# A change to a kernel

A Trainium2 kernel in raw Bass. Each change is traced through the code before it is run; then its result is given, and at the end why.

## The inputs

From the reference program:

~~~python
kernel_name = 'mk_decoder_postln_d1_seqx_r8_82f4a5'
~~~

The reference program's inputs, by name, type and shape:

~~~text
x: float32 [16, 64, 512]
ctx_4096: float32 [16, 64, 512]
pos_BxS2: int32 [16, 64]
mask_BxSxS2_ik0: int32 [16, 64, 64]
L0_attn_Wq: float32 [512, 512]
L0_attn_Wk: float32 [512, 128]
L0_attn_Wv: float32 [512, 128]
L0_attn_Wo: float32 [512, 512]
L0_xattn_Wq: float32 [512, 4096]
L0_xattn_Wk: float32 [512, 1024]
L0_xattn_Wv: float32 [512, 1024]
L0_xattn_Wo: float32 [4096, 512]
L0_ffn_weight: float32 [512, 512]
L0_ffn_bias: float32 [512]
L0_ffn_centroids: float32 [64, 512]
L0_ffn_assignments: int32 [512]
~~~

## The kernel

This version passes the check below. Parts that the changes do not touch are left out, as marked.

~~~python
from contextlib import ExitStack
import concourse.bass as bass
from concourse import mybir
F32 = mybir.dt.float32
F32R = mybir.dt.float32r
I32 = mybir.dt.int32
ALU = mybir.AluOpType
ACT = mybir.ActivationFunctionType
AX = mybir.AxisListType
P = 128
B, S, E = 16, 64, 512
T = B * S // P
EC = E // P
# ... lines 14 to 17 left out
H2, G2, D2 = 32, 8, 128
HG = H2 // G2
SCALE2 = 1.0 / D2 ** 0.5
NEG2 = -1e9 * D2 ** 0.5
UN = 4
U = G2 * UN
NC = 64
# ... lines 25 to 31 left out
def decoder_layer(nc, x, ctx_in, pos, mask, w1q, w1k, w1v, w1o, w2q, w2k, w2v, w2o,
                  fw, fbias, fcent, fassign, c_ident, c_causal, c_rope1, c_rope2, out):
    stack = ExitStack()
    with stack:
        def sb(name, n, dt=F32, p=P):
            return stack.enter_context(nc.sbuf_tensor(name, [p, n], dt))
        def sem(name):
            return stack.enter_context(nc.semaphore(name))
        arena_r = sb("arena_r", 8192 + 25088, F32R)
        arena_f = sb("arena_f", 5120 + 4096 + 1024 + 6784)
        ident = sb("ident", P)
# ... lines 43 to 47 left out
        class Carver:
            def __init__(self, arena, at):
                self.arena, self.at = arena, at
            def take(self, n):
                v = self.arena[:, self.at:self.at + n]
                self.at += n
                return v
        def parts(carver, n):
            return [carver.take(n), carver.take(n)]
        def cut(ap, **kw):
            names = list(kw)
            return ap.rearrange(f"p ({' '.join(names)}) -> p {' '.join(names)}", **kw)
# ... lines 60 to 63 left out
        raw = f.take(5120)
        res = cut(f.take(T * E), t=T, n=E)
        cs = cut(f.take(T * P), t=T, n=P)
        f1, f2, f3 = (Carver(arena_f, f.at) for _ in range(3))
# ... lines 68 to 77 left out
        x_st = f1.take(E)
        t1q, t2q = f1.take(E), f1.take(E)
        t1k, t2k = f1.take(KV1), f1.take(KV1)
        v_raw = f1.take(KV1)
        v_st = cut(f1.take(2 * G1 * D1), b=2, j=4, x=2 * D1)
        sc1 = [f1.take(512), f1.take(512)]
        p1 = [f1.take(512) for _ in range(4)]
        x1n = f1.take(E)
        w1_raw = cut(raw[:, 0:EC * (E + 2 * KV1)], c=EC, n=E + 2 * KV1)
        w1out_raw = cut(raw[:, EC * (E + 2 * KV1):5120], c=HG, n=E)
        r3.at = r2.at
        w2q_s = [cut(v, c=EC, j=2, f=2, n=P) for v in parts(r2, EC * HG * D2)]
        w2kv_s = [cut(v, c=EC, n=2 * D2) for v in parts(r2, EC * 2 * D2)]
        w2o_s = [cut(v, h=HG, n=E) for v in parts(r2, HG * E)]
        qT2 = [cut(v, j=2, b=4, h=2, q=S) for v in parts(r2, HG * 2 * P)]
        cT = [cut(v, c=EC, n=B * S) for v in parts(r2, EC * B * S)]
        kT2 = cut(r2.take(4 * P), i=2, n=2 * P)
        v2 = [[cut(v, i=2, n=D2) for v in parts(r2, 2 * D2)] for _ in range(2)]
        pT2 = [cut(v, i=2, n=2 * P) for v in parts(r2, 4 * P)]
        at2 = [cut(v, h=HG, n=2 * P) for v in parts(r2, HG * 2 * P)]
        u1q, u2q = (cut(f2.take(1024), f=2, j=2, n=2 * P) for _ in range(2))
# ... lines 99 to 107 stand in the diff
        fwT = [cut(v, c=EC, n=E) for v in parts(r3, EC * E)]
        fcT = [cut(v, c=EC, n=NC) for v in parts(r3, EC * NC)]
        masked = [f3.take(E), f3.take(E)]
        fw_raw = cut(raw[:, 0:2048], c=EC, n=E)
        fc_raw = raw[0:NC, 2048:2560]
        bias_b = raw[:, 2560:3072]
        onehot = raw[0:NC, 3072:3584]
        row_sel = raw[:, 3584:4096]
        dots_T = [m[0:NC, :] for m in masked]
        assign_f = raw[0:NC, 4096:4608]
        dots = raw[:, 4608:5120]
# ... lines 119 to 133 left out
        banks = [psum(f"bank{i}")[:] for i in range(4)]
        s_banks = psum("s_bank", 1024)[:]
        banks += [s_banks[:, 0:512], s_banks[:, 512:1024]]
        banks += [psum(f"bank{i}")[:] for i in (6, 7)]
        s_pairs = cut(s_banks, x=8, i=2, k=S)
        cluster_hit = sb("cluster_hit", P, F32)
        ones = sb("ones", P)
        d_w1q, d_w1kv = [sem(f"d_w1q{c}") for c in range(EC)], sem("d_w1kv")
        d_ident, d_w1o, d_x, d_const, d_res = sem("d_ident"), sem("d_w1o"), sem("d_x"), sem("d_const"), sem("d_res")
        d_pos, d_cs = sem("d_pos"), sem("d_cs")
        d_mask, d_ctx, d_v = sem("d_mask"), [sem("d_ctx0"), sem("d_ctx1")], sem("d_v")
        d_w2q, d_w2kv, d_w2o = sem("d_w2q"), sem("d_w2kv"), sem("d_w2o")
        d_fw, d_fc, d_out = sem("d_fw"), sem("d_fc"), sem("d_out")
        s_w1h, s_w1l, s_init, s_dinit = sem("s_w1h"), sem("s_w1l"), sem("s_init"), sem("s_dinit")
        s_w1oh, s_w1ol = sem("s_w1oh"), sem("s_w1ol")
        s_gate = sem("s_gate")
        s_xT, s_xh, s_xl = sem("s_xT"), sem("s_xh"), sem("s_xl")
        s_q, s_kv = sem("s_q"), sem("s_kv")
        s_rq, s_rk, s_qs, s_ks = sem("s_rq"), sem("s_rk"), sem("s_qs"), sem("s_ks")
        s_qh, s_ql, s_kh, s_kl = sem("s_qh"), sem("s_ql"), sem("s_kh"), sem("s_kl")
        s_vr, s_vh, s_vl = sem("s_vr"), sem("s_vh"), sem("s_vl")
        s_qk, s_qke = sem("s_qk"), sem("s_qke")
        s_s, s_cp, s_mx, s_sub = sem("s_s"), sem("s_cp"), sem("s_mx"), sem("s_sub")
        s_ex, s_sum, s_rc, s_pn = sem("s_ex"), sem("s_sum"), sem("s_rc"), sem("s_pn")
        s_pt, s_ph, s_pl = sem("s_pt"), sem("s_ph"), sem("s_pl")
        s_pv, s_ah, s_al, s_wo = sem("s_pv"), sem("s_ah"), sem("s_al"), sem("s_wo")
# ... lines 160 to 166 stand in the diff
        c_q, c_kv, c_rq, c_rk, c_qs, c_ks = (sem(n) for n in ("c_q", "c_kv", "c_rq", "c_rk", "c_qs", "c_ks"))
        c_vh, c_vl, c_kt, c_kh, c_kl, c_qh, c_ql = (
            sem(n) for n in ("c_vh", "c_vl", "c_kt", "c_kh", "c_kl", "c_qh", "c_ql"))
        c_s, c_cr, c_ad, c_cp, c_mx, c_sub, c_ex = (
            sem(n) for n in ("c_s", "c_cr", "c_ad", "c_cp", "c_mx", "c_sub", "c_ex"))
        c_sum, c_rc, c_pn, c_pt, c_ph, c_pl = (sem(n) for n in ("c_sum", "c_rc", "c_pn", "c_pt", "c_ph", "c_pl"))
        c_pv, c_ah, c_al, c_wo, c_acc = (sem(n) for n in ("c_pv", "c_ah", "c_al", "c_wo", "c_acc"))
        f_wT, f_wh, f_wl, f_st, f_var, f_pow, f_xn, f_hit = (
            sem(n) for n in ("f_wT", "f_wh", "f_wl", "f_st", "f_var", "f_pow", "f_xn", "f_hit"))
        f_sel, f_m, f_r, f_nm = sem("f_sel"), sem("f_m"), sem("f_r"), sem("f_nm")
        f_xT, f_xh, f_xl, f_dots, f_dense, f_dn = (
            sem(n) for n in ("f_xT", "f_xh", "f_xl", "f_dots", "f_dense", "f_dn"))
        f_half, f_halfc = sem("f_half"), sem("f_halfc")
        f_v, f_cnt, f_rs, f_ex, f_y, f_g = (sem(n) for n in ("f_v", "f_cnt", "f_rs", "f_ex", "f_y", "f_g"))
        PASSES = ((0, 0), (0, 1), (1, 0))
        def is_unit(u):
            return u < U if isinstance(u, int) else True
        def starts_with(u):
            return isinstance(u, int) and u == 0
        def turns_ctx(u):
            return isinstance(u, int) and u < UN
# ... lines 188 to 193 left out
        def f32(ap):
            return ap.bitcast(F32)
# ... lines 196 to 201 left out
        def _(sp):
# ... lines 203 to 208 left out
            sp.dma_start(ident[:], c_ident).then_inc(d_ident, 16)
            sp.dma_start(pos_i[:], pos).then_inc(d_pos, 16)
            for w, at in ((w1k, E), (w1v, E + KV1)):
                sp.dma_start(w1_raw[:, :, at:at + KV1], w.rearrange("(c p) n -> p c n", p=P)).then_inc(d_w1kv, 16)
            sp.dma_start(rope1[:], c_rope1).then_inc(d_const, 16)
            sp.dma_start(causal[:], c_causal).then_inc(d_const, 16)
            w1o_v = w1o.rearrange("(g h d) n -> g d h n", g=G1, h=HG)
# ... lines 216 to 222 left out
            def stage_v(t, first):
                sp.wait_ge(s_vr, t + 1)
                if not first:
# ... lines 226 to 229 left out
                                     v_raw[S * b:S * b + S].rearrange("p (j x) -> p j x", x=2 * D1)
                                     [:, :, D1 * h:D1 * h + D1]).then_inc(d_v, 16)
# ... lines 232 to 237 stand in the diff
            wq_v = w2q.rearrange("(c p) n -> p c n", p=P)
            wk_v = w2k.rearrange("(c p) n -> p c n", p=P)
            wv_v = w2v.rearrange("(c p) n -> p c n", p=P)
            def load_q(g):
                sp.dma_start(w2q_raw, wq_v[:, :, bass.ds(g * HG * D2, HG * D2)]).then_inc(d_w2q, 16)
# ... lines 243 to 245 left out
            def load_o(g):
                sp.dma_start(w2o_raw, w2o[bass.ds(g * HG * D2, HG * D2), :].rearrange("(h p) n -> p h n", p=P)
                             ).then_inc(d_w2o, 16)
# ... lines 249 to 271 stand in the diff
                    load_kv(g + 1)
                elif c == 1:
                    sp.wait_ge(c_wol, 4 * g + 4)
                    load_q(g + 1)
# ... lines 276 to 284 stand in the diff
            stage_v(T - 2, False)
# ... lines 286 to 296 stand in the diff
                for c in range(UN):
                    slot(UN * g + c, g, c)
            for u in range(U - UN, U - 2):
# ... lines 300 to 306 stand in the diff
            sp.wait_ge(c_cp, U - 2)
            sp.dma_start(assign_i, fassign.rearrange("(o n) -> o n", o=1).broadcast_to([NC, E])).then_inc(d_fc, 16)
# ... lines 309 to 314 left out
        def _(pe):
            def product(bank, lhs, rhs, chunks):
                for c in range(chunks):
                    for n, (a, b) in enumerate(PASSES):
                        mm = pe.matmul(bank, lhs(a, c), rhs(b, c), start=(c == 0 and n == 0),
                                       stop=(c == chunks - 1 and n == 2))
                return mm
            TX, BQ, BKV, TR, SB, BO = banks[0], banks[1], banks[2], banks[3:5], banks[5:7], banks[7]
            def a_stage(t):
                pe.wait_ge(d_x, 16 * (t + 1))
                for c in range(EC):
                    mm = pe.transpose(BQ[:, c * P:(c + 1) * P], x_st[:, c * P:(c + 1) * P], ident[:])
                mm.then_inc(s_xT, 1)
            def b_stage(t, first):
                pe.wait_ge(s_xl, t + 1)
                for c in range(EC):
                    if first:
                        pe.wait_ge(s_w1l, c + 1)
                    for n, (a, b) in enumerate(PASSES):
                        mm = pe.matmul(BQ[:], xt[a][:, c, :], w1[b][:, c, 0:E], start=(c == 0 and n == 0),
                                       stop=(c == EC - 1 and n == 2))
                mm.then_inc(s_q, 1)
            def kv_stage(t, first):
                if first:
                    pe.wait_ge(s_w1l, EC + 1)
# ... lines 340 to 345 stand in the diff
                    pe.wait_ge(s_pl, 4 * v + u - 1)
                pe.wait_ge(s_pn, 4 * v + u + 1)
                for i in range(4):
                    mm = pe.transpose(TR[u % 2][:, i * P:(i + 1) * P], p1[u][:, i * P:(i + 1) * P], ident[:])
                mm.then_inc(s_pt, 1)
            def pv_stage(v, half_, first):
                if half_ == 0:
                    pe.wait_ge(s_vl, v + 1)
                    if not first:
                        pe.wait_ge(s_al, v)
                pe.wait_ge(s_pl, 4 * v + 2 * half_ + 2)
                for j in range(2 * half_, 2 * half_ + 2):
                    for n, (a, k) in enumerate(PASSES):
                        for b in range(2):
                            mm = pe.matmul(BO[:, 2 * P * b:2 * P * (b + 1)], vpad[a][:, b, j * P:(j + 1) * P],
# ... lines 361 to 363 left out
                if half_ == 1:
                    mm.then_inc(s_pv, 1)
            QK = (TX, TR[0], TR[1])
            def qk_stage(t, first):
# ... lines 368 to 370 left out
                for j, (kind, n) in enumerate((("q", 0), ("q", 1), ("k", 0), ("q", 2), ("q", 3), ("k", 1))):
                    if j == 2:
                        pe.wait_ge(s_kl, t + 1)
                    if j >= 3:
                        pe.wait_ge(s_qke, 6 * t + j - 2)
                    elif j > 0 and not first:
                        pe.wait_ge(s_pl, 4 * t - 2 + j)
                    for i in range(4):
                        m = 4 * n + i
                        src = f32(stack_q[:, 2 * m:2 * m + 2, :].rearrange("p h r -> p (h r)")) \
                            if kind == "q" else f32(stack_k[:, m, :])
                        mm = pe.transpose(QK[j % 3][:, i * P:(i + 1) * P], src, ident[:])
                    mm.then_inc(s_qk, 1)
            def wo_stage(v, t, first):
                pe.wait_ge(s_al, v + 1)
                if first:
                    pe.wait_ge(s_w1ol, HG)
                if t is None:
                    pe.wait_ge(s_res, v)
                else:
                    pe.wait_ge(s_qke, 6 * t + 4)
                product(TX[:], lambda a, c: at1[a][:, c, :, :].rearrange("p b q -> p (b q)"),
                        lambda b, c: w1out[b][:, 2 * (c % 2) + c // 2, :], 4).then_inc(s_wo, 1)
            def s_stage(t, units, first):
                even, odd = units
                pe.wait_ge(s_qke, 6 * t + 3 + 3 * (even // 2))
                if even >= 2 or not first:
                    pe.wait_ge(s_cp, 4 * t + odd - 1)
                for i in range(4):
                    g = 4 * (even // 2) + i
                    for b in range(2):
                        for u in units:
                            rows = slice(S * (u % 2), S * (u % 2) + S)
                            mm = pe.matmul(SB[u % 2][:, (4 * b + i) * S:(4 * b + i + 1) * S],
                                           qT1[rows, b, 2 * g:2 * g + 2, :].rearrange("p j q -> p (j q)"),
                                           kT1[rows, g, b * S:(b + 1) * S], start=True, stop=True)
                            if i == 3 and b == 1:
                                mm.then_inc(s_s, 1)
            def x1_stage(w, i, bank=BKV):
# ... lines 410 to 413 left out
                for c in range(EC):
                    mm = pe.transpose(bank[:, c * P:(c + 1) * P], x1n[:, c * P:(c + 1) * P], ident[:])
# ... lines 416 to 424 stand in the diff
                start = not old
                b_stage(i, start)
                if old:
                    pt_stage(v, 0)
                    pt_stage(v, 1)
                if old:
                    pe.wait_ge(s_cp, 4 * i)
                kv_stage(i, start)
# ... lines 433 to 445 stand in the diff
                    pv_stage(v, 0, not oldest)
# ... lines 447 to 452 stand in the diff
            BQ2, BKV2, TR2, BS2, BO2 = banks[0:2], banks[2], banks[3], banks[4:6], banks[6:8]
            def q_proj(c, j, f):
# ... lines 455 to 472 left out
            def ctx_turn(t):
                pe.wait_ge(d_ctx[t % 2], 16 * (t // 2) + 16)
                for c in range(EC):
                    mm = pe.transpose(ctx_bank(t)[:, c * P:(c + 1) * P], ctx_st[t % 2][:, c * P:(c + 1) * P], ident[:])
                mm.then_inc(c_xT, 1)
            def p_turn(u):
                pe.wait_ge(c_pn, u + 1)
                pe.wait_ge(c_kl, u + 1)
                for i in range(2):
                    for h in range(2):
                        mm = pe.transpose(TR2[:, (2 * i + h) * P:(2 * i + h + 1) * P],
# ... lines 484 to 494 stand in the diff
                            mm = pe.matmul(BO2[s][:, 256 * i:256 * i + 256], v2[c % 2][a][rows, i, :],
                                           pT2[b][rows, i, :], start=(n == 0), stop=(n == 2))
                mm.then_inc(c_pv, 1)
# ... lines 498 to 509 stand in the diff
                                       start=(h == 0 and n == 0), stop=(h == HG - 1 and n == 2))
                mm.then_inc(c_wo, 1)
            def scores(u, first):
                pe.wait_ge(c_ql, 2 * u + 2)
                pe.wait_ge(c_kl, u + 1)
                if not first:
                    pe.wait_ge(c_ad, u)
                for h in range(2):
                    for b in range(4):
                        at = 2 * b * S
                        high, low_ = (w[:, h, b].rearrange("p h q -> p (h q)") for w in qT2)
                        pe.matmul(BS2[h][:, at:at + 2 * S], high, kT2[:, :, b * S:(b + 1) * S],
                                  start=True, stop=False, skip_group_check=True)
                        mm = pe.matmul(BS2[h][:, at + S:at + 2 * S], low_, kT2[:, 0, b * S:(b + 1) * S],
                                       start=False, stop=True, skip_group_check=True)
                mm.then_inc(c_s, 1)
            def slot(u, g, c):
                c1, g1 = (c + 1) % UN, g + (c + 1) // UN
                c2, g2 = (c + 2) % UN, g + (c + 2) // UN
                q_next, kv_next = is_unit(u + 2), is_unit(u + 1)
                first = starts_with(u)
                if turns_ctx(u + 1):
                    pe.wait_ge(c_rk, u + 1)
                    pe.wait_ge(c_vl, u + 1)
                    ctx_turn(2 * c1)
                    pe.wait_ge(c_kl, u + 1)
                    ctx_turn(2 * c1 + 1)
                if not first:
                    out_proj(u - 1, 1)
                if q_next:
                    pe.wait_ge(c_wql, 4 * g2 + 4)
                    q_pair(u + 2, c2, 0)
                if kv_next:
                    pe.wait_ge(c_wkl, 2 * g1 + 2)
                    kv_pair(u + 1, c1)
                p_turn(u)
                if q_next:
                    pe.wait_ge(c_rq, 2 * u + 4)
                    q_proj(c2, 1, 0)
                pv(u, c, first)
                if q_next:
                    q_proj(c2, 1, 1).then_inc(c_q, 1)
                if kv_next:
                    k_turn(u + 1, False)
                pe.wait_ge(c_wol, 4 * g + 4)
                out_proj(u, 0)
                if kv_next:
                    scores(u + 1, False)
# ... lines 558 to 611 left out
            WT = (banks[0], banks[1], banks[2], banks[4])
            pe.wait_ge(d_fw, 16)
            pe.wait_ge(c_rq, 2 * U)
            pe.wait_ge(c_rk, U)
            pe.wait_ge(c_vl, U)
            for c in range(EC):
                if c == 3:
                    pe.wait_ge(c_ad, U)
                for j in range(EC):
                    mm = pe.transpose(WT[c][:, j * P:(j + 1) * P], fw_raw[:, j, c * P:(c + 1) * P], ident[:])
                mm.then_inc(f_wT, 1)
            pe.wait_ge(d_fc, 16 * 3)
            pe.wait_ge(f_wl, 1)
            for c in range(EC):
                mm = pe.transpose(banks[0][:, c * NC:(c + 1) * NC], fc_raw[:, c * P:(c + 1) * P], ident[0:NC, 0:NC])
            mm.then_inc(f_wT, 1)
            p_turn(v)
            def x3_turn(t):
                pe.wait_ge(f_xn, t + 1)
                if t < 2:
                    pe.wait_ge(f_wl, t + 2)
                else:
                    pe.wait_ge(f_xl, t - 1)
                for c in range(EC):
                    mm = pe.transpose(banks[1 + t % 2][:, c * P:(c + 1) * P], res[:, t, c * P:(c + 1) * P], ident[:])
                mm.then_inc(f_xT, 1)
            def cluster_dots(half):
                pe.wait_ge(f_wl, EC + 1)
# ... lines 640 to 642 left out
            def dots_turn(half):
                pe.wait_ge(f_halfc, half + 1)
                for t in range(4 * half, 4 * half + 4):
                    mm = pe.transpose(banks[5][:, t * NC:(t + 1) * NC], dots_T[half][:, (t % 4) * P:(t % 4 + 1) * P],
                                      ident[0:NC, 0:NC])
                mm.then_inc(f_dots, 1)
            DB = (banks[3], banks[4], banks[6], banks[7], banks[1], banks[2])
            def dense(t):
                if t >= len(DB):
                    pe.wait_ge(f_dn, t - len(DB) + 1)
                product(DB[t % len(DB)][:], lambda a, c: xT[a][:, c, t * P:(t + 1) * P],
                        lambda b, c: fwT[b][:, c, :], EC).then_inc(f_dense, 1)
            x3_turn(0)
            x3_turn(1)
            pv(v, v % UN, False)
            pe.wait_ge(c_wol, 4 * G2)
            out_proj(v, 0)
            x3_turn(2)
            out_proj(v, 1)
# ... lines 662 to 668 stand in the diff
            x3_turn(7)
            cluster_dots(0)
# ... lines 671 to 674 left out
            pe.wait_ge(c_acc, 2 * U)
# ... lines 676 to 684 left out
        def _(act):
            def copy(dst, src, done):
                act.activation(dst, src, ACT.Copy).then_inc(done, 1)
            def x_high(t):
                act.wait_ge(s_xT, t + 1)
                copy(xt[0], banks[1][:].rearrange("p (c n) -> p c n", c=EC), s_xh)
# ... lines 691 to 693 left out
            for c in range(EC):
                act.wait_ge(d_w1q[c], 16)
                copy(w1[0][:, c, 0:E], w1_raw[:, c, 0:E], s_w1h)
            act.wait_ge(d_w1kv, 32)
            copy(w1[0][:, :, E:], w1_raw[:, :, E:], s_w1h)
# ... lines 699 to 710 stand in the diff
                    act.wait_ge(s_pv, v)
                copy(pT1[0][:, :, 2 * (u // 2):2 * (u // 2) + 2, u % 2, :],
                     banks[3 + u % 2][:].rearrange("p (b j n) -> p b j n", b=2, j=2), s_ph)
            def at_high(v, first):
                act.wait_ge(s_pv, v + 1)
                if not first:
                    act.wait_ge(s_wo, v)
                copy(at1[0], banks[7][:].rearrange("p (b a q) -> p a b q", b=2, a=4), s_ah)
            def expo(v, u):
                act.wait_ge(s_sub, 4 * v + u + 1)
                act.activation(p1[u], p1[u], ACT.Exp, scale=SCALE1).then_inc(s_ex, 1)
            def tile_steps(i):
                following, old, oldest = tile_stages(i)
                v, w = i - 1, i - 2
                if old:
# ... lines 726 to 728 left out
                if old:
                    act.wait_ge(s_qk, 6 * i)
                copy(stack_q.rearrange("p h (a b d) -> p h a b d", a=2, b=2)[:, :, 0],
# ... lines 732 to 747 left out
                if old:
                    act.wait_ge(s_s, 4 * i)
                for j, kind in enumerate("qqkqqk"):
                    act.wait_ge(s_qk, 6 * i + j + 1)
                    if j == 3 and following:
                        x_high(i + 1)
                    src = banks[(0, 3, 4)[j % 3]][:].rearrange("p (g n) -> p g n", g=4)
                    if kind == "q":
                        copy(qT1[:, :, 4 * n_q:4 * n_q + 4, :].rearrange("p b j q -> p j b q"),
                             src.rearrange("p g (b q) -> p g b q", b=2), s_qke)
                        n_q += 1
                    else:
                        copy(kT1[:, 4 * n_k:4 * n_k + 4, :], src, s_qke)
# ... lines 761 to 763 left out
                    wq_high(0, 3)
# ... lines 765 to 770 stand in the diff
                    act.wait_ge(s_pv, i)
                copy(v_blocks(vpad[0]), v_st, s_vh)
                if oldest:
                    act.wait_ge(s_x1n, w + 1)
                    copy(res[:, bass.ds(w, 1), :].rearrange("p t n -> p (t n)"), x1n, s_x1c)
# ... lines 776 to 781 left out
            def x1_high(w, bank=banks[2]):
                act.wait_ge(s_x1T, w + 1)
                copy(xT[0][:, :, bass.ds(w * P, P)], bank[:].rearrange("p (c n) -> p c n", c=EC), s_x1h)
            def wq_high(g, h):
                act.wait_ge(d_w2q, 16 * (g + 1))
                copy(head_of(w2q_s[0], h), raw_head(h), c_wqh)
            def wkv_high(g, i):
                act.wait_ge(d_w2kv, 32 * (g + 1))
                copy(w2kv_s[0][:, 2 * i:2 * i + 2, :], w2kv_raw[:, 2 * i:2 * i + 2, :], c_wkh)
            def wo_high(g, h):
                act.wait_ge(d_w2o, 16 * (g + 1))
                copy(w2o_s[0][:, h, :], w2o_raw[:, h, :], c_woh)
            def ctx_high(t):
                act.wait_ge(c_xT, t + 1)
# ... lines 796 to 819 stand in the diff
            def exponents(u):
                act.wait_ge(c_sub, u + 1)
                act.activation(p2, p2, ACT.Exp, scale=SCALE2).then_inc(c_ex, 1)
            def slot(u, g, c):
                c1 = (c + 1) % UN
# ... lines 825 to 837 stand in the diff
                    else:
# ... lines 839 to 850 stand in the diff
                        wq_high(g + 1, h)
# ... lines 852 to 858 stand in the diff
            tile_steps(1)
# ... lines 860 to 868 left out
            q_high(0, 0)
            q_high(0, 1)
            act.wait_ge(s_x1n, v)
            copy(res[:, v - 1, :], x1n, s_x1c)
            v_high(0, 0)
            x1_high(v - 1, banks[7])
            k_high(0)
            act.wait_ge(s_x1n, T)
            copy(res[:, v, :], x1n, s_x1c)
            x1_high(v, banks[7])
            for u in range(UN):
                slot(u, 0, u)
            with act.Fori(1, G2 - 1) as g:
                for c in range(UN):
                    slot(UN * g + c, g, c)
            for u in range(U - UN, U - 1):
                slot(u, G2 - 1, u % UN)
            v = U - 1
            corrections(v)
            exponents(v)
            def fw_high(c):
                act.wait_ge(f_wT, c + 1)
                copy(fwT[0][:, c, :], banks[(0, 1, 2, 4)[c]][:], f_wh)
            def x3_high(t):
                act.wait_ge(f_xT, t + 1)
                copy(xT[0][:, :, t * P:(t + 1) * P], banks[1 + t % 2][:].rearrange("p (c n) -> p c n", c=EC), f_xh)
            def dots_copy(half):
                act.wait_ge(f_half, half + 1)
# ... lines 897 to 907 stand in the diff
            dots_copy(1)
# ... lines 909 to 915 left out
        def _(pool):
# ... lines 917 to 925 left out
            def gather_rope(t):
                pool.indirect_dma_start(cs[:, t, :], None, c_rope2,
# ... lines 928 to 944 left out
            def tile_steps(i):
                following, old, oldest = tile_stages(i)
# ... lines 947 to 989 left out
            def wo_low(g, h):
                pool.wait_ge(c_woh, 4 * g + h + 1)
                pool.tensor_tensor(w2o_s[1][:, h, :], w2o_raw[:, h, :], f32(w2o_s[0][:, h, :]),
                                   ALU.subtract).then_inc(c_wol, 1)
            def shift(u):
                pool.wait_ge(c_mx, u + 1)
                if not starts_with(u):
                    pool.wait_ge(c_pt, u)
                pool.tensor_tensor(cut(p2, b=8, k=S), cut(sc2, b=8, k=S), bcast(mx2, 2, S),
                                   ALU.subtract).then_inc(c_sub, 1)
            def normalise(u):
                pool.wait_ge(c_rc, u + 1)
                pool.tensor_tensor(cut(p2, b=8, k=S), cut(p2, b=8, k=S), bcast(sm2, 2, S),
                                   ALU.mult).then_inc(c_pn, 1)
            def slot(u, g, c):
                split = not (isinstance(g, int) and g == G2 - 1)
                shift(u)
                normalise(u)
                if c == 0:
                    wo_low(g, 0)
                if is_unit(u + 2):
                    sum_q(u + 2, 0)
                if c == 0:
                    wo_low(g, 1)
                if is_unit(u + 1):
                    sum_k(u + 1)
                if split and c == 1:
                    wq_low(g + 1, 0)
                if is_unit(u + 2):
                    sum_q(u + 2, 1)
                if split and c == 1:
                    wq_low(g + 1, 1)
                if split and c == 2:
                    wkv_low(g + 1, 0)
                    wkv_low(g + 1, 1)
# ... lines 1025 to 1069 left out
        def _(dve):
            def low(dst, src, high, done):
                dve.tensor_tensor(dst, src, f32(high), ALU.subtract).then_inc(done, 1)
# ... lines 1073 to 1140 left out
            def total(v, u):
                dve.wait_ge(s_ex, 4 * v + u + 1)
# ... lines 1143 to 1145 left out
            def tile_steps(i):
                following, old, oldest = tile_stages(i)
# ... lines 1148 to 1198 left out
            def ctx_low(t):
                dve.wait_ge(c_xh, t + 1)
                low(cT[1][:, :, t * P:(t + 1) * P], ctx_bank(t)[:].rearrange("p (c n) -> p c n", c=EC),
                    cT[0][:, :, t * P:(t + 1) * P], c_xl)
            def rope2_q(u, c, j):
                dve.wait_ge(c_q, 2 * u + j + 1)
                if not starts_with(u):
                    dve.wait_ge(d_qs, 64 * u)
                q = banks[j][:].rearrange("p (f n) -> p f n", f=2)
                tok = slice(2 * c * P, 2 * c * P + 2 * P)
                dve.tensor_tensor(u1q[:, :, j, :], q, bcast(cosT[:, tok], 1, 2), ALU.mult)
                dve.tensor_tensor(u2q[:, :, j, :], q, bcast(sinT[:, tok], 1, 2), ALU.mult).then_inc(c_rq, 1)
            def rope2_k(u, c, first):
                dve.wait_ge(c_kv, u + 1)
                if not first:
# ... lines 1214 to 1216 left out
                cos = bcast(cs[:, 2 * c:2 * c + 2, 0:64], 2, 2)
                sin = cs[:, 2 * c:2 * c + 2, 64:128]
                dve.tensor_tensor(t1, k, cos, ALU.mult)
                dve.scalar_tensor_tensor(t2[:, :, 0, :], k[:, :, 1, :], -1.0, sin, ALU.mult, ALU.mult)
# ... lines 1221 to 1227 stand in the diff
            def add_out(v, c, i):
                dve.wait_ge(c_wo, 2 * v + i + 1)
                y = res[:, 2 * c + i, :]
                dve.tensor_tensor(y, banks[6 + i][:], y, ALU.add).then_inc(c_acc, 1)
            def accumulate(v, c, i):
                add_out(v, c, i)
                if isinstance(v, int) and v >= U - UN:
                    dve.wait_ge(c_acc, 2 * v + i + 1)
                    stats(2 * c + i, 2 * c + i)
# ... lines 1237 to 1250 left out
            def masked_max2(u, c):
# ... lines 1252 to 1255 left out
                dve.tensor_tensor(cut(sc2, x=8, k=S), s_pairs[:, :, 0, :], cut(corr2, x=8, k=S), ALU.add).then_inc(c_ad, 1)
                dve.wait_ge(c_ad, u + 1)
# ... lines 1258 to 1262 left out
            def total2(v):
                dve.wait_ge(c_ex, v + 1)
# ... lines 1265 to 1277 stand in the diff
            def wq_low(g, h):
                dve.wait_ge(c_wqh, 4 * g + h + 1)
                low(head_of(w2q_s[1], h), raw_head(h), head_of(w2q_s[0], h), c_wql)
            def slot(u, g, c):
                c1, c2 = (c + 1) % UN, (c + 2) % UN
# ... lines 1283 to 1313 stand in the diff
                accumulate(u, c, 0)
            def values_low(u, c):
                dve.wait_ge(c_vh, u + 1)
                low(v2[c % 2][1], banks[2][:].rearrange("p (i n) -> p i n", i=2)[:, :, D2:2 * D2], v2[c % 2][0], c_vl)
# ... lines 1318 to 1326 left out
            p_low(v, 0)
            total(v, 3)
# ... lines 1329 to 1335 stand in the diff
            rope2_q(0, 0, 1)
            stats1(v - 1)
# ... lines 1338 to 1342 left out
            q2_low(0, 0)
            q2_low(0, 1)
# ... lines 1345 to 1348 left out
            values_low(0, 0)
# ... lines 1350 to 1363 left out
            for u in range(U - UN, U - 1):
                slot(u, G2 - 1, u % UN)
# ... lines 1366 to 1369 left out
            def fw_low(c):
                dve.wait_ge(f_wh, c + 1)
                low(fwT[1][:, c, :], banks[(0, 1, 2, 4)[c]][:], fwT[0][:, c, :], f_wl)
            def x3_low(t):
                dve.wait_ge(f_xh, t + 1)
                at = slice(t * P, (t + 1) * P)
                low(xT[1][:, :, at], banks[1 + t % 2][:].rearrange("p (c n) -> p c n", c=EC), xT[0][:, :, at], f_xl)
            v, c = U - 1, UN - 1
# ... lines 1378 to 1381 left out
            total2(v)
            fw_low(0)
# ... lines 1384 to 1395 stand in the diff
            x3_low(0)
            x3_low(1)
            norm_tile(4)
            norm_tile(5)
            accumulate(v, c, 0)
            x3_low(2)
            norm_tile(6)
            accumulate(v, c, 1)
# ... lines 1404 to 1412 left out
            dve.wait_ge(c_wol, 4 * G2)
# ... lines 1414 to 1502 left out
~~~

## The check

Each version is built for the chip and then run in the instruction-level simulator with its race detector on. The run must end, and the outputs must be finite and agree with the reference within bounds. A version can fail by a data race, a semaphore race, a deadlock, NaN or inf, wrong values, a read of memory that it has not written, or a refusal by the build. The simulator fills memory that was never written with NaN and refuses most reads of bytes that still belong to an earlier tile. The race detector takes semaphore waits and drains, with what follows from them, as order. Queue order serves between TensorE's matmuls and transposes, except in the row-tile case below; on another engine it does not order a compute instruction's write after an earlier compute instruction's read, whatever the distance. It also counts as data races, when nothing orders them, two engines on one PSUM bank and 32-partition quadrant, reads included; two matmuls from different row tiles of one tiling mode into one bank and quadrant; and two Pool instructions in which different Q7 cores both read or both write the same 16 partitions, the cores being counted from each operand's start partition. A wait on an engine's compute instruction covers its earlier compute instructions. Most reads of SBUF or PSUM bytes last written under another tensor's name are refused, padding included.

## Change 1, to the kernel above

~~~diff
--- before.py
+++ after.py
@@ -99,9 +99,12 @@
         u1k, u2k = f2.take(256), f2.take(256)
         p2 = f2.take(512)
         sc2, corr2 = f2.take(512), f2.take(512)
+        q_st = cut(f2.take(HG * 2 * P), j=2, b=4, h=2, q=S)
+        assert f2.at <= 17024
         f2.at = f1.at
         ctx_st = [f2.take(E), f2.take(E)]
         cosT, sinT = raw[:, 0:B * S], raw[:, B * S:2 * B * S]
+        turned = raw[:, 2048:3072]
         w2kv_raw = cut(raw[:, 2048:3072], c=EC, n=256)
         w2q_raw = cut(raw[:, 3072:5120], c=EC, n=512)
         w2o_raw = cut(raw[:, 3072:5120], h=HG, n=E)
@@ -160,7 +163,7 @@
         s_res, s_ln, s_lp, s_x1n = sem("s_res"), sem("s_ln"), sem("s_lp"), sem("s_x1n")
         s_x1c, s_x1T, s_x1h, s_x1l = sem("s_x1c"), sem("s_x1T"), sem("s_x1h"), sem("s_x1l")
         r_neg, r_turn, r_table = sem("r_neg"), sem("r_turn"), sem("r_table")
-        d_qs = sem("d_qs")
+        d_qs, d_table = sem("d_qs"), sem("d_table")
         c_xT, c_xh, c_xl = sem("c_xT"), sem("c_xh"), sem("c_xl")
         c_wqh, c_wql, c_wkh, c_wkl = sem("c_wqh"), sem("c_wql"), sem("c_wkh"), sem("c_wkl")
         c_woh, c_wol = sem("c_woh"), sem("c_wol")
@@ -232,6 +235,10 @@
             sp.wait_ge(s_dinit, 5)
             stage_v(0, True)
             next_x(2)
+            sp.wait_ge(r_table, 2)
+            for table, half_ in ((cosT, 0), (sinT, S)):
+                for h in range(2):
+                    sp.dma_start(table[S * h:S * h + S, :], turned[half_:half_ + S, :]).then_inc(d_table, 16)
             with sp.Fori(1, T - 2) as t:
                 stage_v(t, False)
                 next_x(t + 2)
@@ -249,23 +256,23 @@
             def load_ctx(t):
                 sp.dma_start(ctx_st[t % 2], ctx_in[t * P:(t + 1) * P, :]).then_inc(d_ctx[t % 2], 16)
             def stage_q(u):
+                if not starts_with(u):
+                    sp.wait_ge(c_ql, 2 * u)
                 sp.wait_ge(c_qs, 4 * u + 4)
-                if not starts_with(u):
-                    sp.wait_ge(c_s, u)
                 for f in range(2):
                     for h in range(2):
-                        sp.dma_start(f32(qT2[1][S * f:S * f + S, :, :, h, :].rearrange("p j b q -> p (j b) q")),
+                        sp.dma_start(q_st[S * f:S * f + S, :, :, h, :].rearrange("p j b q -> p (j b) q"),
                                      u1q[S * h:S * h + S, f].rearrange("p j (b q) -> p (j b) q", b=4)
                                      ).then_inc(d_qs, 16)
             def slot(u, g, c):
                 last = isinstance(g, int) and g == G2 - 1
-                if is_unit(u + 1):
-                    stage_q(u + 1)
                 if turns_ctx(u + 2):
                     for t in (2 * c + 4, 2 * c + 5):
                         sp.wait_ge(c_xT, t - 1)
                         load_ctx(t)
                 if last:
+                    if is_unit(u + 2):
+                        stage_q(u + 2)
                     return
                 if c == 0:
                     sp.wait_ge(c_wkl, 2 * g + 2)
@@ -276,9 +283,11 @@
                 elif c == 2:
                     sp.wait_ge(c_wql, 4 * g + 8)
                     load_o(g + 1)
+                stage_q(u + 2)
             sp.wait_ge(s_w1l, EC + 1)
             sp.wait_ge(s_w1ol, HG)
             load_q(0)
+            sp.wait_ge(d_table, 64)
             load_kv(0)
             load_ctx(0)
             load_ctx(1)
@@ -286,11 +295,12 @@
             stage_v(T - 1, False)
             sp.wait_ge(c_wql, 4)
             load_o(0)
-            sp.wait_ge(s_qk, 6 * T)
+            sp.wait_ge(s_ex, 4 * T)
             stage_q(0)
             for t in (2, 3):
                 sp.wait_ge(c_xT, t - 1)
                 load_ctx(t)
+            stage_q(1)
             for u in range(UN):
                 slot(u, 0, u)
             with sp.Fori(1, G2 - 1) as g:
@@ -300,7 +310,6 @@
                 slot(u, G2 - 1, u % UN)
             sp.wait_ge(c_rq, 2 * U)
             sp.dma_start(fw_raw, fw.rearrange("(c p) n -> p c n", p=P)).then_inc(d_fw, 16)
-            slot(U - 2, G2 - 1, UN - 2)
             sp.wait_ge(c_wkl, 2 * G2)
             sp.dma_start(fc_raw, fcent).then_inc(d_fc, 16)
             sp.dma_start(bias_b, fbias.rearrange("(o n) -> o n", o=1).broadcast_to([P, E])).then_inc(d_fc, 16)
@@ -340,6 +349,8 @@
                 product(BKV[:, 0:2 * KV1], lambda a, c: xt[a][:, c, :],
                         lambda b, c: w1[b][:, c, E:E + 2 * KV1], EC).then_inc(s_kv, 1)
             def pt_stage(v, u):
+                if isinstance(v, int) and v == 0 and u < 2:
+                    pe.wait_ge(r_table, u + 1)
                 if u < 2:
                     pe.wait_ge(s_qke, 6 * v + 5 + u)
                 else:
@@ -416,9 +427,11 @@
                 mm.then_inc(s_x1T, 1)
             def table_turn():
                 pe.wait_ge(d_cs, 16 * T)
-                for t in range(T):
-                    mm = pe.transpose(s_banks[:, t * P:(t + 1) * P], cs[:, t, :], ident[:])
-                mm.then_inc(r_turn, 1)
+                pe.wait_ge(s_qke, 6)
+                for n in range(2):
+                    for t in range(4):
+                        mm = pe.transpose(banks[3 + n][:, t * P:(t + 1) * P], cs[:, 4 * n + t, :], ident[:])
+                    mm.then_inc(r_turn, 1)
             def tile_steps(i):
                 following, old, oldest = tile_stages(i)
                 v, w = i - 1, i - 2
@@ -433,13 +446,9 @@
                 if old:
                     pt_stage(v, 2)
                     pt_stage(v, 3)
-                if isinstance(i, int) and i == 0:
-                    table_turn()
                 if following:
                     pe.wait_ge(s_rq, i + 1)
                     a_stage(i + 1)
-                if isinstance(i, int) and i == 0:
-                    pe.wait_ge(r_table, 4)
                 qk_stage(i, start)
                 s_stage(i, (0, 1), start)
                 if old:
@@ -447,6 +456,8 @@
                     pv_stage(v, 1, not oldest)
                 if oldest:
                     x1_stage(w, i)
+                if start:
+                    table_turn()
                 s_stage(i, (2, 3), start)
                 if old:
                     wo_stage(v, i, not oldest)
@@ -484,11 +495,11 @@
                                           p2[:, (2 * h + i) * P:(2 * h + i + 1) * P], ident[:])
                 mm.then_inc(c_pt, 1)
             def pv(u, c, first):
-                pe.wait_ge(c_pl, u + 1)
                 pe.wait_ge(c_vl, u + 1)
                 if not first:
                     pe.wait_ge(c_acc, 2 * u)
                 for i in range(2):
+                    pe.wait_ge(c_pl, 2 * u + i + 1)
                     for n, (a, b) in enumerate(PASSES):
                         for s in range(2):
                             rows = slice(S * s, S * s + S)
@@ -498,12 +509,12 @@
             def k_turn(u, first):
                 pe.wait_ge(c_ks, u + 1)
                 if not first:
-                    pe.wait_ge(c_pl, u)
+                    pe.wait_ge(c_pl, 2 * u)
                 for i in range(2):
                     mm = pe.transpose(TR2[:, i * P:(i + 1) * P], u1k[:, i * P:(i + 1) * P], ident[:])
                 mm.then_inc(c_kt, 1)
             def out_proj(u, i):
-                pe.wait_ge(c_al, 2 * u + 2)
+                pe.wait_ge(c_al, 4 * u + 2 * i + 2)
                 for h in range(HG):
                     for n, (a, b) in enumerate(PASSES):
                         mm = pe.matmul(BO2[i][:], at2[a][:, h, i * P:(i + 1) * P], w2o_s[b][:, h, :],
@@ -662,7 +673,7 @@
             x3_turn(3)
             x3_turn(4)
             pe.wait_ge(f_wl, EC + 1)
-            pe.wait_ge(c_pl, U)
+            pe.wait_ge(c_pl, 2 * U)
             dense(0)
             x3_turn(5)
             x3_turn(6)
@@ -699,12 +710,9 @@
             act.wait_ge(d_w1o, 16 * G1)
             for h in range(HG):
                 copy(w1out[0][:, h, :], w1out_raw[:, h, :], s_w1oh)
-            def table_copy():
-                act.wait_ge(s_w1l, EC + 1)
-                act.wait_ge(r_turn, 1)
-                for table, src in ((cosT, s_banks[0:S, :]), (sinT, s_banks[S:P, :])):
-                    for h in range(2):
-                        copy(table[S * h:S * h + S, :], src, r_table)
+            def table_copy(n):
+                act.wait_ge(r_turn, n + 1)
+                copy(turned[:, 512 * n:512 * n + 512], banks[3 + n][:], r_table)
             def p_high(v, u, first):
                 act.wait_ge(s_pt, 4 * v + u + 1)
                 if u == 0 and not first:
@@ -765,6 +773,9 @@
                 if old:
                     at_high(v, not oldest)
                 expo(i, 0)
+                if not old:
+                    table_copy(0)
+                    table_copy(1)
                 expo(i, 1)
                 act.wait_ge(d_v, 64 * (i + 1))
                 if old:
@@ -796,24 +807,28 @@
                 copy(cT[0][:, :, t * P:(t + 1) * P], ctx_bank(t)[:].rearrange("p (c n) -> p c n", c=EC), c_xh)
             def q_high(u, j):
                 act.wait_ge(d_qs, 64 * u + 64)
-                copy(qT2[0][:, j], f32(qT2[1][:, j]), c_qh)
+                if starts_with(u):
+                    act.wait_ge(s_qk, 6 * T)
+                else:
+                    act.wait_ge(c_s, u)
+                copy(qT2[0][:, j], q_st[:, j], c_qh)
             def k_high(u):
                 act.wait_ge(c_kt, u + 1)
                 copy(kT2[:, 0, :], banks[3][:, 0:2 * P], c_kh)
             def v_high(u, c):
                 act.wait_ge(c_rk, u + 1)
                 copy(v2[c % 2][0], banks[2][:].rearrange("p (i n) -> p i n", i=2)[:, :, D2:2 * D2], c_vh)
-            def p2_high(u, first):
+            def p2_high(u, i):
                 act.wait_ge(c_pt, u + 1)
-                if not first:
+                if not starts_with(u):
                     act.wait_ge(c_pv, u)
-                copy(pT2[0], banks[3][:].rearrange("p (i n) -> p i n", i=2), c_ph)
-            def at2_high(u, s):
+                copy(pT2[0][:, i, :], banks[3][:, 2 * P * i:2 * P * i + 2 * P], c_ph)
+            def at2_high(u, i, s):
                 act.wait_ge(c_pv, u + 1)
                 if not starts_with(u):
                     act.wait_ge(c_wo, 2 * u)
-                copy(at2[0].rearrange("p h (i s q) -> p s i h q", i=2, s=2)[:, s],
-                     banks[6 + s][:].rearrange("p (i h q) -> p i h q", i=2, h=HG), c_ah)
+                copy(at2[0][:, :, P * i + S * s:P * i + S * s + S],
+                     banks[6 + s][:, 2 * P * i:2 * P * i + 2 * P].rearrange("p (h q) -> p h q", h=HG), c_ah)
             def corrections(u):
                 act.wait_ge(c_s, u + 1)
                 copy(cut(corr2, x=8, k=S), s_pairs[:, :, 1, :], c_cr)
@@ -825,13 +840,13 @@
                 kv_next = is_unit(u + 1)
                 split = not (isinstance(g, int) and g == G2 - 1)
                 corrections(u)
+                if kv_next:
+                    q_high(u + 1, 0)
+                    q_high(u + 1, 1)
                 if turns_ctx(u + 1):
                     ctx_high(2 * c1)
                     ctx_high(2 * c1 + 1)
                 exponents(u)
-                if kv_next:
-                    q_high(u + 1, 0)
-                    q_high(u + 1, 1)
                 if c == 0:
                     if starts_with(u):
                         act.wait_ge(s_wo, T)
@@ -839,12 +854,14 @@
                         act.wait_ge(c_wo, 2 * u)
                     for h in range(HG):
                         wo_high(g, h)
-                p2_high(u, starts_with(u))
-                at2_high(u, 0)
-                at2_high(u, 1)
+                p2_high(u, 0)
+                p2_high(u, 1)
+                for i in range(2):
+                    at2_high(u, i, 0)
+                    at2_high(u, i, 1)
                 if kv_next:
+                    k_high(u + 1)
                     v_high(u + 1, c1)
-                    k_high(u + 1)
                 if split and c == 1:
                     act.wait_ge(c_q, 2 * u + 6)
                     for h in range(HG):
@@ -852,7 +869,6 @@
                 if split and c == 2:
                     wkv_high(g + 1, 0)
                     wkv_high(g + 1, 1)
-            table_copy()
             act.wait_ge(s_init, 3)
             tile_steps(0)
             act.wait_ge(d_res, 16)
@@ -897,11 +913,13 @@
                 copy(dots_T[half], banks[4 * half][0:NC, :], f_halfc)
             for c in range(EC):
                 fw_high(c)
-            p2_high(v, False)
+            p2_high(v, 0)
+            p2_high(v, 1)
             act.wait_ge(f_wT, EC + 1)
             copy(fcT[0], banks[0][:, 0:EC * NC].rearrange("p (c n) -> p c n", c=EC), f_wh)
-            at2_high(v, 0)
-            at2_high(v, 1)
+            for i in range(2):
+                at2_high(v, i, 0)
+                at2_high(v, i, 1)
             for t in range(T):
                 x3_high(t)
             dots_copy(0)
@@ -1221,7 +1239,7 @@
                 dve.tensor_tensor(t2[:, :, 1, :], k[:, :, 0, :], sin, ALU.mult).then_inc(c_rk, 1)
             def q2_low(u, j):
                 dve.wait_ge(c_qh, 2 * u + j + 1)
-                low(qT2[1][:, j], f32(qT2[1][:, j]), qT2[0][:, j], c_ql)
+                low(qT2[1][:, j], q_st[:, j], qT2[0][:, j], c_ql)
             def k2_low(u):
                 dve.wait_ge(c_kh, u + 1)
                 low(kT2[:, 1, :], banks[3][:, 0:2 * P], kT2[:, 0, :], c_kl)
@@ -1265,13 +1283,13 @@
                 dve.tensor_reduce(sm2, cut(p2, b=8, k=S), AX.X, ALU.add).then_inc(c_sum, 1)
                 dve.wait_ge(c_sum, v + 1)
                 dve.reciprocal(sm2, sm2).then_inc(c_rc, 1)
-            def p2_low(v):
-                dve.wait_ge(c_ph, v + 1)
-                low(pT2[1], banks[3][:].rearrange("p (i n) -> p i n", i=2), pT2[0], c_pl)
-            def at2_low(u, s):
-                dve.wait_ge(c_ah, 2 * u + s + 1)
-                at = [w.rearrange("p h (i s q) -> p s i h q", i=2, s=2)[:, s] for w in at2]
-                low(at[1], banks[6 + s][:].rearrange("p (i h q) -> p i h q", i=2, h=HG), at[0], c_al)
+            def p2_low(u, i):
+                dve.wait_ge(c_ph, 2 * u + i + 1)
+                low(pT2[1][:, i, :], banks[3][:, 2 * P * i:2 * P * i + 2 * P], pT2[0][:, i, :], c_pl)
+            def at2_low(u, i, s):
+                dve.wait_ge(c_ah, 4 * u + 2 * i + s + 1)
+                at = [w[:, :, P * i + S * s:P * i + S * s + S] for w in at2]
+                low(at[1], banks[6 + s][:, 2 * P * i:2 * P * i + 2 * P].rearrange("p (h q) -> p h q", h=HG), at[0], c_al)
             def wo_low(g, h):
                 dve.wait_ge(c_woh, 4 * g + h + 1)
                 low(w2o_s[1][:, h, :], w2o_raw[:, h, :], w2o_s[0][:, h, :], c_wol)
@@ -1283,31 +1301,35 @@
                 q_next, kv_next = is_unit(u + 2), is_unit(u + 1)
                 split = not (isinstance(g, int) and g == G2 - 1)
                 masked_max2(u, c)
+                if not starts_with(u):
+                    accumulate(u - 1, (c - 1) % UN, 1)
+                if kv_next:
+                    q2_low(u + 1, 0)
                 if turns_ctx(u + 1):
                     ctx_low(2 * c1)
                     ctx_low(2 * c1 + 1)
-                if not starts_with(u):
-                    accumulate(u - 1, (c - 1) % UN, 1)
                 total2(u)
                 if kv_next:
-                    q2_low(u + 1, 0)
                     q2_low(u + 1, 1)
                 if q_next:
                     rope2_q(u + 2, c2, 0)
                 if c == 0:
                     wo_low(g, 2)
-                    wo_low(g, 3)
                 if kv_next:
                     rope2_k(u + 1, c1, False)
-                p2_low(u)
-                at2_low(u, 0)
-                at2_low(u, 1)
-                if kv_next:
-                    values_low(u + 1, c1)
+                p2_low(u, 0)
+                p2_low(u, 1)
+                if c == 0:
+                    wo_low(g, 3)
+                at2_low(u, 0, 0)
+                at2_low(u, 0, 1)
                 if q_next:
                     rope2_q(u + 2, c2, 1)
+                at2_low(u, 1, 0)
+                at2_low(u, 1, 1)
                 if kv_next:
                     k2_low(u + 1)
+                    values_low(u + 1, c1)
                 if split and c == 1:
                     wq_low(g + 1, 2)
                     wq_low(g + 1, 3)
@@ -1329,7 +1351,7 @@
             p_low(v, 1)
             dve.wait_ge(s_kl, T)
             dve.wait_ge(s_vl, T)
-            dve.wait_ge(r_table, 4)
+            dve.wait_ge(d_table, 64)
             rope2_q(0, 0, 0)
             p_low(v, 2)
             p_low(v, 3)
@@ -1384,12 +1406,14 @@
             fw_low(1)
             fw_low(2)
             norm_tile(2)
-            p2_low(v)
+            p2_low(v, 0)
+            p2_low(v, 1)
             fw_low(3)
             dve.wait_ge(c_acc, 2 * v)
             stats(2 * c - 1, 2 * c - 1)
-            at2_low(v, 0)
-            at2_low(v, 1)
+            for i in range(2):
+                at2_low(v, i, 0)
+                at2_low(v, i, 1)
             norm_tile(3)
             dve.wait_ge(f_wh, EC + 1)
             low(fcT[1], banks[0][:, 0:EC * NC].rearrange("p (c n) -> p c n", c=EC), fcT[0], f_wl)
~~~

### Trace

**Step 1. Hunks in order.**
- Carves: `q_st` (1024 columns of `arena_f`), an assert, and `turned = raw[:, 2048:3072]`.
- Semaphore `d_table`.
- SP: waits `r_table` 2, then four DMAs `turned` to `cosT`/`sinT`.
- `stage_q`: waits `c_ql` 2u instead of `c_s`, and writes `q_st` instead of `qT2[1]`.
- SP slots stage u+2; `d_table` 64 stands before `load_kv(0)`; `s_ex` 4T replaces `s_qk` 6T; `stage_q(1)` is added; `slot(U - 2)` goes.
- PE: `pt_stage` gains `r_table` waits; `table_turn` moves and uses banks 3 and 4; `pv`, `k_turn`, `out_proj` and the dense wait are recounted.
- ACT: `table_copy(n)`; `q_high` reads `q_st`; `p2_high` and `at2_high` are split by i; `slot` is reordered.
- DVE: `q2_low`, `p2_low` and `at2_low` are split to match; `slot` is reordered; `d_table` replaces `r_table`.

**Step 2. Space.** `f1` starts at 5120+4096+1024 = 10240. KV1 is 128, since `w1_raw` must end at 3072 for `w1out_raw` to fill 3072 to 5120. With D1 = 16 and G1 = 8, `f1` takes 512+1024+256+128+256+1024+2048+512 = 5760, to 16000; `ctx_st` ends at 17024, the arena's size. If the left-out lines do not move `f2`, `u1q` to `corr2` take 4096 and `q_st` is 14336 to 15360. It fits, and stays clear of `ctx_st` and of `x1n` at 15488.

**Step 3. Does `q_st` overwrite live `p1`?** It covers parts of `p1[1]` to `p1[3]`. The wait `s_ex` 4T alone would leave the last tile's sums and transposes open. `stage_q(0)` also waits `c_qs` 4, the rotated sums of unit 0, fed by `rope2_q(0, 0, 1)`. On DVE that follows `p_low(v, 3)`, which follows the high copies and hence the PE transposes of `p1`. The wait inside `sum_q` is left out; given that it waits for `c_rq`, the overlap is ordered.

**Step 4. Table path.** `turned`, `cosT` and `sinT` overlay `w1_raw`, and `table_copy` lost its `s_w1l` wait. PE passes `pe.wait_ge(s_w1l, EC + 1)` in `kv_stage(0)` before `table_turn`, so `r_turn` carries it. Banks 3 and 4 are free after `s_qke` 6. Their next writes are `pt_stage(0, 0)` and `pt_stage(0, 1)`, which wait `r_table` 1 and 2. Rows 0 to 63 of `turned` are cosine and 64 to 127 sine, each sent to both halves. `load_kv(0)` overwrites `turned` only after all four DMAs, at `d_table` 64. Progress: `expo(0, 0)` needs only the scores issued before `table_turn`, so ACT reaches `table_copy`, and SP's wait ends.

**Step 5. `stage_q` two units ahead.** The trips are: 0 and 1 before the slots; slots 0 to 3 stage 2 to 5; g = 1 stages 6 to 9; g = 6 stages 26 to 29; slots 28 and 29 stage 30 and 31. None is lost with `slot(U - 2)`. Reuse of `q_st` by unit u waits `c_ql` 2u, which is both lows of unit u−1, and those wait for the highs. `q_high(u)` waits `c_s` u before it replaces `qT2[0]`, and the lows inherit that. `d_qs` batches do not mix, since `rope2_q(u)` waits 64u. For slot u, `q_high(u + 1)` needs ropes and lows of slot u−1, so no cycle appears in the printed lines.

**Step 6. New counts.** `c_pl` gives two per unit: `pv` waits 2u+1 and 2u+2, `k_turn(u)` waits 2u, dense waits 64. `c_al` gives four: `out_proj(u, i)` waits 4u+2 for i = 0 and 4u+4 for i = 1, matching the i-major order of the lows. The numbers agree with the operands read from `at2`.

**Step 7. Does splitting `p2` put two engines on bank 3?** ACT issues
`p2_high(u, 0)`
`p2_high(u, 1)`,
which read `banks[3]` columns 0 to 255 and then 256 to 511, all partitions. For u = 0 both wait only `c_pt` 1; for later units also `c_pv` u. DVE's `p2_low(0, 0)` waits `c_ph` 1, which the first copy raises, and reads `banks[3]` columns 0 to 255. Nothing makes `p2_high(0, 1)` wait for `c_pl`, and `p2_low(0, 0)` does not wait for `c_ph` 2. ACT's second read and DVE's first read are therefore unordered in one bank and in all four quadrants. The Trainium skill's PSUM page says that ScalarE and VectorE reads of one bank and quadrant collide, disjoint columns included. The old single copy and its low were ordered by `c_ph`.

**Step 8. Does the attention output survive `out_proj`?** `pv` fills both column halves of banks 6 and 7: `BO2[s][:, 256 * i:256 * i + 256]`, with i the half and s the bank. The new order on ACT is (i, s) = (0,0), (0,1), (1,0), (1,1), so bank 6 is read at the first and third copies. DVE's `at2_low(0, 0, 0)` waits `c_ah` 1 and reads bank 6; ACT's third copy reads bank 6 without a `c_al` wait. That is a second collision of the same kind.

Worse, PE's `out_proj(0, 0)` waits `c_al` 2, raised by `at2_low(0, 0, 0)` and `at2_low(0, 0, 1)`. It then writes `BO2[0][:]`, all 512 columns of bank 6, from `start=True`. The right half of bank 6 still has to be read by `at2_high(0, 1, 0)` and `at2_low(0, 1, 0)`. The latter comes after `rope2_q(u + 2, c2, 1)` on DVE. PE's other waits before it, `c_wol` and those of `k_turn`, do not require `c_al` 3. So the write is unordered with reads of the same bytes, and if it lands first, the values of half 1 are lost. `out_proj(0, 1)` waits `c_al` 4 and is covered for bank 7.

**Step 9. Remaining places.** `k_high` before `v_high` is matched by `k2_low` before `values_low`; bank 3 and bank 2 are separate, and `p_turn` still waits `c_kl`. In DVE's slot 0, `wo_low(0, 3)` after `p2_low` still precedes what PE needs for `out_proj(0, 0)`, and `p_turn` comes before that on PE, so no cycle arises. The new operands are legal: ACT and DVE read fp32 PSUM and SBUF, and the DMAs touch only SBUF.

**Step 10. Weighing.** The table move, `q_st` and the counts close on printed waits and, where lines are left out, on assumed ones. The splits do not. Bank 3 is read by ACT and DVE with no order in the first unit, bank 6 likewise, and `out_proj(u, 0)` may overwrite the unread half of bank 6. The missing orders hold on every schedule. Wrong values could follow from the last one, but the race detector should meet the unordered accesses first. The forecast is a data race, with bank 3 in slot 0 the likely first report.

Verdict before the run: it fails with a data race (chance of passing: 4 in 100).

### Result

The version failed with a data race.

~~~text
PsumBankConflict: PSUM bank conflict (core 0): DVE READ(bank3) and the earlier Activation READ(bank3) both use PSUM bank 3, partitions 0-31, and nothing orders them: the earlier instruction is Activation instruction #215 and engine DVE is only synchronized with Activation instructions through #214.
Prior Instruction I-3590 : ACT Activation wait:S[c_pt]>=1 out=[dt.float32r@arena_r_set+30464:[[33280, 128], [1, 256]]] in=[dt.float32@bank3_set+256:[[512, 128], [1, 256]], 0, 1, 0] func=ActivationFunctionType.Copy  update:S[c_ph]++1
Current Instruction I-5064 : DVE TensorTensor wait:S[c_ph]>=1 out=[dt.float32r@arena_r_set+30720:[[33280, 128], [1, 256]]] in=[dt.float32@bank3_set:[[512, 128], [1, 256]], dt.float32@arena_r_set+30208:[[33280, 128], [1, 256]]] op=AluOpType.subtract  update:S[c_pl]++1
~~~

## Trying a fix

Step 7 found it: I-5064 is `p2_low(0, 0)` past `c_ph` 1, covering Activation #214; I-3590, #215, is `p2_high(0, 1)` at bank3+256. Lows must follow both copies of their bank; step 8's banks 6 and 7 likewise, and `out_proj(u, 0)` needs the third low.

~~~diff
--- before.py
+++ after.py
@@ -515,5 +515,5 @@
                 mm.then_inc(c_kt, 1)
             def out_proj(u, i):
-                pe.wait_ge(c_al, 4 * u + 2 * i + 2)
+                pe.wait_ge(c_al, 4 * u + i + 3)
                 for h in range(HG):
                     for n, (a, b) in enumerate(PASSES):
@@ -1285,8 +1285,8 @@
                 dve.reciprocal(sm2, sm2).then_inc(c_rc, 1)
             def p2_low(u, i):
-                dve.wait_ge(c_ph, 2 * u + i + 1)
+                dve.wait_ge(c_ph, 2 * u + 2)
                 low(pT2[1][:, i, :], banks[3][:, 2 * P * i:2 * P * i + 2 * P], pT2[0][:, i, :], c_pl)
             def at2_low(u, i, s):
-                dve.wait_ge(c_ah, 4 * u + 2 * i + s + 1)
+                dve.wait_ge(c_ah, 4 * u + s + 3)
                 at = [w[:, :, P * i + S * s:P * i + S * s + S] for w in at2]
                 low(at[1], banks[6 + s][:, 2 * P * i:2 * P * i + 2 * P].rearrange("p (h q) -> p h q", h=HG), at[0], c_al)
~~~

Both bank 3 copies now precede either low. Bank 6 is copied at counts 1 and 3, bank 7 at 2 and 4, so 4u+s+3 covers each. `out_proj(u, 0)` waits for the low `(1, 0)`, whose `rope2_q` predecessor needs only projections that PE issues earlier, so no cycle appears. The split operands and orders stay. The remaining risk is a second fault in the moved table, `q_st` or a left-out lead-in line, which the early report would have hidden. Chance of passing: 80 in 100.

The patched version passed the check.

The pass confirms that the three waits together order the copies and lows on banks 3, 6 and 7 and keep `out_proj(u, 0)` behind bank 6's last low. No wait was tested alone, and the patched version was not run on a chip. It cures the fault and gives up overlap: the first low no longer runs beside the second copy, and `out_proj(u, 0)` waits for one more low and, where one is issued, for the `rope2_q` before it. "Lows must follow both copies" is too strong: separate banks for the halves, or copies that wait for lows, would also serve. "Needs only projections" omits `dve.wait_ge(d_qs, 64 * u)`, a wait on the DMAs of `stage_q`.

## Why change 1 failed

The rule, from the check and the PSUM page of the Trainium skill alike: two engines may not access one bank and quadrant unordered, reads of disjoint columns included. Before the change one copy read all of bank 3, and `dve.wait_ge(c_ph, v + 1)` put the low pass after it.

A second rule decides `out_proj(u, 0)`: a write needs order after the reads of the bytes that it replaces, and a count of two lows says nothing of the third.

A chip would be harmed where the reads overlap: that page reports ScalarE and VectorE reads of one bank and quadrant raising `PSUM_COLLISION` with mostly wrong data. This kernel was not run on a chip.

The trace in hindsight. Step 7 decided it, naming the pair, the bank and the column halves that the message prints. The recount agrees with it and with steps 2 and 6 on the counts: `q_st` ends at 15360 if `f2` starts where step 2 puts it, `c_pl` reaches 64, and the failing `out_proj` waits `c_al` 4u+2 and 4u+4. Step 6's counts match the operands, but only step 8 asks whether the write's whole bank is free. Step 1 is wrong in one detail: `q2_low` already took `j`, and the change only gives it `q_st` to read and moves its calls apart; only `p2_low` and `at2_low` were split.

Step 8's faults were not reported, as the run stopped first. The patched version mends them with `c_ah` 4u+s+3 and `c_al` 4u+i+3; no run had those faults alone, so the message for them was never seen.

Step 2 assumed where `f2` starts, step 3 the left-out wait in `sum_q`, and step 4 part of ACT's order. The pass is consistent with these assumptions, but it does not show the left-out lines.

To carry over. When one PSUM evacuation is split into column halves with a second engine following each half, check whether the first engine's next half lies in the same bank and quadrant: a count raised by the first half orders nothing against the read of the second. Check also whether the next writer of that bank waits for both halves.
